# A change to a kernel

A Trainium2 kernel in Tile for eight cores. Each change is traced through the code before it is run; then its result is given, and at the end why.

## The inputs

From the reference program:

~~~python
kernel_name = 'mk_metaformer_d1_conv_nchw768_r4_2f63f2'
_drawn_inputs = setup_float32
def setup_float32(seed: int=0):
    np.random.seed(seed)
    _w = jnp.asarray
    def _rec_inputs():
        import jax
        import jax.numpy as jnp
        _gk = jax.random.key(0)
        x = -0.0002221 + 1 * jax.random.normal(jax.random.fold_in(_gk, 1), (8, 192, 16, 16), jnp.float32)
        return x
    x = _rec_inputs()
    def _L0_conv_setup():
        import jax, jax.numpy as jnp
        import numpy as np
        K = 7
        PAD = K // 2
        EPS = 1e-12
        def _offsets():
            offs = []
            offs += [(i, i) for i in range(K)]
            offs += [(i, K // 2) for i in range(K)]
            offs += [(i, K - 1 - i) for i in range(K)]
            offs += [(K // 2, i) for i in range(K)]
            return offs
        key = jax.random.key(0)
        k1, k2, k3 = jax.random.split(key, 3)
        B, C, H, W = (8, 192, 16, 16)
        OUT_C = 192
        feature = jax.random.normal(k1, (B, C, H, W), dtype=jnp.float32)
        conv_w = jax.random.normal(k2, (OUT_C, C + 4 * K), dtype=jnp.float32) * 0.02
        conv_b = jax.random.normal(k3, (OUT_C,), dtype=jnp.float32) * 0.02
        return {'feature': feature, 'conv_w': conv_w, 'conv_b': conv_b}
    _L0_conv_all = _L0_conv_setup()
    _L0_conv_in = {k: v for k, v in _L0_conv_all.items() if k in ('conv_w', 'conv_b')}
    del _L0_conv_all
    def _L0_ffn_setup():
        import jax, jax.numpy as jnp
        import numpy as np
        E = 8
        TOP_K = 2
        CAP_RATIO = 1.2
        key = jax.random.key(0)
        k1, k2, k3, k4 = jax.random.split(key, 4)
        B, L, D, H = (2, 512, 192, 512)
        x = jax.random.normal(k1, (B, L, D), dtype=jnp.float32)
        Wg = jax.random.normal(k2, (D, E), dtype=jnp.float32) * 0.02
        W1 = jax.random.normal(k3, (E, D, 2 * H), dtype=jnp.float32) * 0.02
        W2 = jax.random.normal(k4, (E, H, D), dtype=jnp.float32) * 0.02
        return {'x': x, 'Wg': Wg, 'W1': W1, 'W2': W2}
    _L0_ffn_all = _L0_ffn_setup()
    _L0_ffn_in = {k: v for k, v in _L0_ffn_all.items() if k in ('Wg', 'W1', 'W2')}
    del _L0_ffn_all
    return {'x': x, 'L0_conv_conv_w': _L0_conv_in['conv_w'], 'L0_conv_conv_b': _L0_conv_in['conv_b'], 'L0_ffn_Wg': _L0_ffn_in['Wg'], 'L0_ffn_W1': _L0_ffn_in['W1'], 'L0_ffn_W2': _L0_ffn_in['W2']}
def setup_float32(seed=0):
    import zlib
    import numpy as np
    out = dict(_drawn_inputs(seed))
    spreads = {}
    factors = {'L0_conv_conv_b': 2.894, 'L0_ffn_Wg': 5.361, 'L0_ffn_W1': 4.639, 'L0_ffn_W2': 4.642}
    for name, (base, spread) in spreads.items():
        noise = np.random.default_rng([zlib.crc32(name.encode()), seed]).standard_normal(out[name].shape)
        drawn = base * np.exp(spread * noise) if base else spread * noise
        out[name] = jnp.asarray(drawn.astype(out[name].dtype))
    for name, factor in factors.items():
        out[name] = (out[name] * factor).astype(out[name].dtype)
    return out
def setup_inputs():
    return {k: jnp.asarray(v).astype(jnp.bfloat16) for k, v in setup_float32(0).items()}
~~~

## The kernel

This version passes the check below. Lines that stand in the diff are not repeated here, as marked.

~~~python
import numpy as np
import concourse.bass as bass
from concourse import mybir
from concourse.libnrt import PhysicalAddress, get_dma_mask_from_physical, logical_to_physical_core_id
F32 = mybir.dt.float32
BF16 = mybir.dt.bfloat16
U32 = mybir.dt.uint32
# ... lines 8 to 13 stand in the diff
PAD = 52
GROUPS = [list(range(8))]
def input_shard_spec():
    return {"x": (("core_a", "core_b", "hbm"), None, None, None)}
def offsets():
    K = 7
    o = [(i, i) for i in range(K)] + [(i, 3) for i in range(K)]
    o += [(i, K - 1 - i) for i in range(K)] + [(3, i) for i in range(K)]
    return [(r - 3, c - 3) for r, c in o]
def valid_table():
    t = np.zeros((128, 2, 28), np.float32)
    for blk in range(2):
        for p in range(128):
            h, w = divmod(blk * 128 + p, 16)
            for k, (dr, dc) in enumerate(offsets()):
                t[p, blk, k] = 0 <= h + dr < 16 and 0 <= w + dc < 16
    return t.reshape(128, 56)
def kernel(tc, ins, outs):
    nc = tc.nc
    x, out = ins["x"], outs[0]
    cw_d, cb_d = ins["L0_conv_conv_w"], ins["L0_conv_conv_b"]
    wg_d, w1_d, w2_d = ins["L0_ffn_Wg"], ins["L0_ffn_W1"], ins["L0_ffn_W2"]
    vt_d = nc.inline_tensor(valid_table(), name="valid_tab")
    with (
# ... lines 38 to 43 stand in the diff
        cw = cp.tile([96, 2, 220], BF16, name="cw")
        nc.scalar.dma_start(cw[:], cw_d.rearrange("(j p) c -> p j c", p=96))
        wcT = cp.tile([29, 192], BF16, name="wcT")
# ... lines 47 to 57 stand in the diff
                                  w1_d[e, :, 512 * hlf:512 * hlf + 512].rearrange("(j p) f -> p j f", p=64))
            b = cp.tile([128, 4, 192], BF16, name=f"w2_{e}")
# ... lines 60 to 301 stand in the diff
~~~

## The check

Each version is built for the chip and then run in the instruction-level simulator with its race detector on. The run must end, and the outputs must be finite and agree with the reference within bounds. A version can fail by a data race, a semaphore race, a deadlock, NaN or inf, wrong values, a read of memory that it has not written, or a refusal by the build. The simulator fills memory that was never written with NaN and refuses most reads of bytes that still belong to an earlier tile. Tile gives a tile its slot at its first write; tiles of one tag take their slots in the order in which the code first writes them, while other ready work may be reordered; a deadlock over slots is found when the kernel is built.

## Change 1, to the kernel above

~~~diff
--- before.py
+++ after.py
@@ -8,6 +8,7 @@
 ALU = mybir.AluOpType
 ACTF = mybir.ActivationFunctionType
 POOL = mybir.EngineType.Pool
+ORDERED = {mybir.EngineType.PE, mybir.EngineType.DVE, mybir.EngineType.Activation}
 B, C, HW = 8, 192, 256
 E, H = 8, 512
 CAP = 307
@@ -38,6 +39,7 @@
         tc.sbuf_pool(name="c", bufs=1) as cp,
         tc.sbuf_pool(name="wk", bufs=3) as wk,
         tc.psum_pool(name="ps", bufs=1) as ps,
+        tc.manual_schedule(engines=ORDERED),
     ):
         xc = cp.tile([96, 2, 256], BF16, name="xc")
         nc.sync.dma_start(xc[:], x[0].rearrange("(j p) h w -> p j (h w)", p=96))
@@ -47,11 +49,8 @@
         nc.sync.dma_start(wcT[28:29, :], cb_d.rearrange("(a c) -> a c", a=1))
         vt = cp.tile([128, 2, 28], F32, name="vt")
         nc.sync.dma_start(vt[:], vt_d[:, :].rearrange("p (b k) -> p b k", b=2))
-        wg = cp.tile([128, 3, 8], BF16, name="wg")
-        for hlf in range(2):
-            nc.sync.dma_start(wg[64 * hlf:64 * hlf + 64], wg_d.rearrange("(j p) e -> p j e", p=64))
         w1, w2 = [], []
-        for e in range(E):
+        def load_expert(e):
             a = cp.tile([128, 3, 512], BF16, name=f"w1_{e}")
             for hlf in range(2):
                 nc.sync.dma_start(a[64 * hlf:64 * hlf + 64],
@@ -60,242 +59,334 @@
             nc.sync.dma_start(b[:], w2_d[e].rearrange("(p b) d -> p b d", b=4))
             w1.append(a)
             w2.append(b)
-        ident = cp.tile([128, 128], BF16, name="ident")
-        nc.gpsimd.memset(ident[:], 1.0)
-        nc.gpsimd.affine_select(ident[:], ident[:], [[-1, 128]], ALU.is_equal, 0.0, base=0, channel_multiplier=1)
+        wg = cp.tile([128, 3, 8], BF16, name="wg")
+        wgl = cp.tile([128, 2, 8], BF16, name="wgl")
+        nc.gpsimd.memset(wgl[:], 0.0)
+        load_expert(0)
+        for hlf in range(2):
+            nc.sync.dma_start(wg[64 * hlf:64 * hlf + 64], wg_d.rearrange("(j p) e -> p j e", p=64))
+        nc.sync.dma_start(wgl[:, 0, :], wg_d[0:128, :])
+        nc.sync.dma_start(wgl[0:64, 1, :], wg_d[128:192, :])
+        for e in range(1, E):
+            load_expert(e)
+        warm = cp.tile([1, 1], F32, name="warm")
+        nc.vector.memset(warm[:], 0.0)
+        nc.scalar.activation(warm[:], warm[:], ACTF.Silu)
+        shift = cp.tile([128, 384], BF16, name="shift")
+        nc.vector.memset(shift[:], 1.0)
+        nc.gpsimd.affine_select(shift[:], shift[:], [[-1, 384]], ALU.is_equal, 0.0, base=128, channel_multiplier=1)
+        ident = shift[:, 128:256]
+        cen = cp.tile([96, 96], BF16, name="cen")
+        nc.vector.tensor_scalar(cen[:], ident[:96, :96], 192.0, -1.0, op0=ALU.mult, op1=ALU.add)
+        neg1 = cp.tile([96, 96], BF16, name="neg1")
+        nc.vector.memset(neg1[:], -1.0)
         ones = cp.tile([128, 128], BF16, name="ones")
         nc.vector.memset(ones[:], 1.0)
+        mh = cp.tile([128, 4], F32, name="mh")
+        nc.vector.memset(mh[:], -0.5)
         prods = cp.tile([96, 13, 2, PAD + 256], BF16, name="prods")
-        nc.gpsimd.memset(prods[:, :, :, 0:PAD], 0.0)
-        nc.gpsimd.memset(prods[:, :, :, PAD + 204:PAD + 256], 0.0)
+        nc.vector.memset(prods[:, :, :, 0:PAD], 0.0)
+        nc.vector.memset(prods[:, :, :, PAD + 204:PAD + 256], 0.0)
         corrT = cp.tile([29, 256], BF16, name="corrT")
-        nc.vector.memset(corrT[:], 1.0)
+        nc.gpsimd.memset(corrT[:], 1.0)
+        lo = cp.tile([128, 2, 256], BF16, name="lo")
+        nc.gpsimd.memset(lo[:, :, 192:256], 0.0)
         tri = cp.tile([128, 128], BF16, name="tri")
         nc.gpsimd.memset(tri[:], 1.0)
         nc.gpsimd.affine_select(tri[:], tri[:], [[1, 128]], ALU.is_ge, 0.0, base=0, channel_multiplier=-1)
         iota8 = cp.tile([128, 8], F32, name="iota8")
         nc.gpsimd.iota(iota8[:], [[1, 8]], base=0, channel_multiplier=0, allow_small_or_imprecise_dtypes=True)
-        below = cp.tile([8, 8, 128], BF16, name="below")
+        below = cp.tile([8, 8], BF16, name="below")
         nc.gpsimd.memset(below[:], 1.0)
-        nc.gpsimd.affine_select(below[:], below[:], [[1, 8], [0, 128]], ALU.is_gt, 0.0, base=0, channel_multiplier=-1)
-        pid = nc.vector.partition_id()
-        lower = cp.tile([8, 1, 128], BF16, name="lower")
-        nc.vector.tensor_copy(lower[:], below[:, bass.ds(pid, 1), :])
-        X = ps.tile([128, 2, 192], F32, name="X", tag="m0")
+        nc.gpsimd.affine_select(below[:], below[:], [[1, 8]], ALU.is_gt, 0.0, base=0, channel_multiplier=-1)
+        cps = ps.tile([96, 2, 256], F32, name="cps", tag="g", bufs=3)
+        for j in range(2):
+            for i in range(2):
+                nc.tensor.matmul(cps[:, j, :], (cen if i == j else neg1)[:], xc[:, i, :], start=(i == 0), stop=(i == 1))
+        X = ps.tile([128, 2, 192], F32, name="X", tag="g", bufs=3)
         for blk in range(2):
             for j in range(2):
                 nc.tensor.matmul(X[:, blk, 96 * j:96 * j + 96], xc[:, j, 128 * blk:128 * blk + 128], ident[:96, :96],
                                  start=(blk + j == 0), stop=True, skip_group_check=True)
-        st = wk.tile([128, 2, 6], F32, name="st")
-        mv = cp.tile([128, 2, 2], F32, name="mv")
-        for blk in range(2):
-            nc.vector.bn_stats(st[:, blk, :], X[:, blk, :])
-            nc.vector.bn_aggr(mv[:, blk, :], st[:, blk, :])
-        m, var = mv[:, :, 0:1], mv[:, :, 1:2]
-        mh = cp.tile([128, 2, 1], F32, name="mh")
-        nc.gpsimd.memset(mh[:], -0.5)
-        r = cp.tile([128, 2, 1], F32, name="r")
-        q = cp.tile([128, 2, 1], F32, name="q")
-        nc.vector.tensor_scalar(q[:], var, 192.0, None, op0=ALU.mult)
-        nc.vector.tensor_scalar(r[:], var, 1e-6, None, op0=ALU.add)
-        nc.gpsimd.tensor_tensor(q[:], q[:], mh[:], ALU.pow)
-        nc.gpsimd.tensor_tensor(r[:], r[:], mh[:], ALU.pow)
-        nc.vector.scalar_tensor_tensor(q[:], r[:], 1e12, q[:], ALU.mult, ALU.min)
-        negr = cp.tile([128, 2, 1], F32, name="negr")
-        nc.gpsimd.tensor_scalar(negr[:], r[:], -1.0, None, op0=ALU.mult)
-        ft = cp.tile([128, 2, 192], BF16, name="ft")
-        for blk in range(2):
-            nc.vector.tensor_scalar(ft[:, blk, :], X[:, blk, :], mv[:, blk, 0:1], q[:, blk, :],
-                                    op0=ALU.subtract, op1=ALU.mult)
-        fT = ps.tile([96, 2, 256], BF16, name="fT", tag="g", bufs=2)
-        for blk in range(2):
-            for j in range(2):
-                nc.tensor.transpose(fT[:, j, 128 * blk:128 * blk + 128], ft[:, blk, 96 * j:96 * j + 96], ident[:])
-        fc = cp.tile([96, 2, 256], BF16, name="fc")
-        nc.vector.tensor_copy(fc[:], fT[:])
+        cc_ = cp.tile([96, 2, 256], BF16, name="cc_")
+        nc.scalar.mul(cc_[:, 0, :], cps[:, 0, :], 1.0 / 192)
+        nc.vector.tensor_scalar(cc_[:, 1, :], cps[:, 1, :], 1.0 / 192, None, op0=ALU.mult)
         WT = cp.tile([96, 2, 192], BF16, name="WT")
         wps = ps.tile([96, 2, 192], BF16, name="wps", tag="u", bufs=2)
         for oj in range(2):
             for j in range(2):
                 nc.tensor.transpose(wps[:, j, 96 * oj:96 * oj + 96], cw[:, oj, 96 * j:96 * j + 96], ident[:96, :96])
-        nc.scalar.copy(WT[:], wps[:])
         wcps = ps.tile([28, 192], BF16, name="wcps", tag="u", bufs=2)
         for oj in range(2):
             nc.tensor.transpose(wcps[:, 96 * oj:96 * oj + 96], cw[:, oj, 192:220], ident[:96, :96])
-        nc.scalar.copy(wcT[0:28, :], wcps[:])
-        wsp = ps.tile([128, 192], F32, name="wsp", tag="y", bufs=2)
-        for j in range(2):
-            nc.tensor.matmul(wsp[:], ones[:96, :], WT[:, j, :], start=(j == 0), stop=(j == 1))
-        ws = cp.tile([128, 192], F32, name="ws")
-        nc.scalar.copy(ws[:], wsp[:])
-        WX = ps.tile([128, 2, 192], F32, name="WX", tag="y", bufs=2)
-        for blk in range(2):
-            for j in range(2):
-                nc.tensor.matmul(WX[:, blk, :], xc[:, j, 128 * blk:128 * blk + 128], WT[:, j, :],
-                                 start=(j == 0), stop=(j == 1))
-        corr = ps.tile([128, 2, 28], F32, name="corr", tag="m1")
+        corr = ps.tile([128, 2, 28], F32, name="corr", tag="y0")
+        R0 = ps.tile([128, 2], F32, name="R0", tag="m")
         def window(k, n0, j):
             return prods[:, k, j, PAD + n0:PAD + n0 + 128]
-        nc.scalar.activation(prods[:, 12, :, PAD:PAD + 256], fc[:], ACTF.Square)
-        for blk in range(2):
-            for j in range(2):
-                nc.tensor.matmul(corr[:, blk, 3:28:7], window(12, 128 * blk, j), ones[:96, 0:4],
+        nc.scalar.activation(prods[:, 12, :, PAD:PAD + 256], cps[:], ACTF.Square, scale=1.0 / 192)
+        for blk in range(2):
+            for j in range(2):
+                nc.tensor.matmul(R0[:, blk:blk + 1], window(12, 128 * blk, j), ones[:96, 0:1],
                                  start=(j == 0), stop=(j == 1))
+        nc.scalar.copy(WT[:], wps[:])
+        nc.scalar.copy(wcT[0:28, :], wcps[:])
         offs = offsets()
-        half = [(o, dr * 16 + dc) for o, (dr, dc) in enumerate(offs) if dr * 16 + dc > 0]
+        flat = [dr * 16 + dc for dr, dc in offs]
+        half = [(o, s) for o, s in enumerate(flat) if s > 0]
         index = {dd: o for o, dd in enumerate(offs)}
-        for k, (o, s) in enumerate(half):
+        pooled = {2, 5}
+        def product(k):
+            o, s = half[k]
+            eng = nc.gpsimd if k in pooled else nc.vector
+            eng.tensor_tensor(prods[:, k, :, PAD:PAD + 256 - s], cc_[:, :, 0:256 - s], cc_[:, :, s:256], ALU.mult)
+        def product_sums(k):
+            o, s = half[k]
             neg = index[(-offs[o][0], -offs[o][1])]
-            eng = nc.gpsimd if k % 4 == 3 else nc.vector
-            eng.tensor_tensor(prods[:, k, :, PAD:PAD + 256 - s], fc[:, :, 0:256 - s], fc[:, :, s:256], ALU.mult)
             for blk in range(2):
                 for col, n0 in ((o, 128 * blk), (neg, 128 * blk - s)):
                     for j in range(2):
                         nc.tensor.matmul(corr[:, blk, col:col + 1], window(k, n0, j), ones[:96, 0:1],
                                          start=(j == 0), stop=(j == 1))
+        order = [k for k in range(12) if k not in pooled]
+        product(2)
+        for k in order[:3]:
+            product(k)
+            product_sums(k)
+        pw = cp.tile([128, 2, 2], F32, name="pw")
+        rq = cp.tile([128, 2, 2], F32, name="rq")
+        nc.vector.tensor_scalar(pw[:, 0, :], R0[:], 1.0 / 192, 1e-6, op0=ALU.mult, op1=ALU.add)
+        nc.vector.tensor_copy(pw[:, 1, :], R0[:])
+        nc.gpsimd.tensor_tensor(rq[:].rearrange("p a b -> p (a b)"), pw[:].rearrange("p a b -> p (a b)"), mh[:],
+                                ALU.pow)
+        product(5)
+        r = rq[:, 0, :]
+        for k in order[3:6]:
+            product(k)
+            product_sums(k)
+        q = cp.tile([128, 2, 1], F32, name="q")
+        nc.vector.scalar_tensor_tensor(q[:, :, 0], r, 1e12, rq[:, 1, :], ALU.mult, ALU.min)
+        qq = cp.tile([128, 2, 2], BF16, name="qq")
+        nc.vector.tensor_copy(qq[:, 0, :], q[:, :, 0])
+        nc.vector.tensor_tensor(qq[:, 1, :], q[:, :, 0], qq[:, 0, :], ALU.subtract)
+        WC = ps.tile([128, 2, 192], F32, name="WC", tag="g", bufs=3)
+        for blk in range(2):
+            for j in range(2):
+                nc.tensor.matmul(WC[:, blk, :], cc_[:, j, 128 * blk:128 * blk + 128], WT[:, j, :],
+                                 start=(j == 0), stop=(j == 1))
+        qs = ps.tile([128, 28, 2, 2], F32, name="qs", tag="y1")
+        for o, s in enumerate(flat):
+            nc.tensor.matmul(qs[:, o], shift[:, 128 + s:256 + s], qq[:], start=True, stop=(s == 0),
+                             skip_group_check=True)
+            if s > 0:
+                nc.tensor.matmul(qs[:, o, :, 0], shift[:, s:128 + s], qq[:, :, 1], start=False, stop=True,
+                                 skip_group_check=True)
+            elif s < 0:
+                nc.tensor.matmul(qs[:, o, :, 1], shift[:, 256 + s:384 + s], qq[:, :, 0], start=False, stop=True,
+                                 skip_group_check=True)
+        for k in order[6:]:
+            product(k)
+            product_sums(k)
+        for k in sorted(pooled):
+            product_sums(k)
+        qh = cp.tile([128, 2, 28], F32, name="qh")
+        nc.vector.tensor_copy(qh[:], qs[:, :, 0, :].rearrange("p o b -> p b o"))
+        nc.vector.tensor_tensor(qh[:], qh[:], qs[:, :, 1, :].rearrange("p o b -> p b o"), ALU.add)
+        nc.vector.tensor_tensor(qh[:], qh[:], vt[:], ALU.mult)
+        nc.vector.tensor_tensor(qh[:], qh[:], q[:].to_broadcast([128, 2, 28]), ALU.mult)
+        for col in range(3, 28, 7):
+            nc.scalar.copy(corr[:, :, col], R0[:])
         corrm = cp.tile([128, 2, 28], BF16, name="corrm")
-        nc.vector.tensor_tensor(corrm[:], corr[:], vt[:], ALU.mult)
-        cT = ps.tile([28, 256], BF16, name="cT", tag="g", bufs=2)
-        for blk in range(2):
-            nc.tensor.transpose(cT[:, 128 * blk:128 * blk + 128], corrm[:, blk, :], ident[:])
-        nc.scalar.copy(corrT[0:28, :], cT[:])
+        nc.vector.tensor_tensor(corrm[:], corr[:], qh[:], ALU.mult)
+        cT = ps.tile([28, 256], BF16, name="cT", tag="m")
+        for blk in range(2):
+            nc.tensor.transpose(cT[:, 128 * blk:128 * blk + 128], corrm[:, blk, :], ident)
+        nc.vector.tensor_copy(corrT[0:28, :], cT[:])
         for blk in range(2):
             nc.tensor.matmul(X[:, blk, :], corrT[:, 128 * blk:128 * blk + 128], wcT[:], start=False, stop=True,
                              skip_group_check=True)
-        t = cp.tile([128, 2, 192], F32, name="t")
         acc = cp.tile([128, 2, 192], F32, name="acc")
-        for blk in range(2):
-            nc.vector.scalar_tensor_tensor(t[:, blk, :], ws[:], mv[:, blk, 0:1], WX[:, blk, :], ALU.mult, ALU.subtract)
-        for blk in range(2):
-            nc.vector.scalar_tensor_tensor(acc[:, blk, :], t[:, blk, :], negr[:, blk, :], X[:, blk, :],
-                                           ALU.mult, ALU.add)
-        st2 = cp.tile([128, 2, 6], F32, name="st2")
-        mv2 = cp.tile([128, 2, 2], F32, name="mv2")
-        for blk in range(2):
-            nc.vector.bn_stats(st2[:, blk, :], acc[:, blk, :])
-            nc.vector.bn_aggr(mv2[:, blk, :], st2[:, blk, :])
+        st = cp.tile([128, 2, 6], F32, name="st")
+        mv = cp.tile([128, 2, 2], F32, name="mv")
         r2 = cp.tile([128, 2, 1], F32, name="r2")
-        nc.vector.tensor_scalar(r2[:], mv2[:, :, 1:2], 1e-5, None, op0=ALU.add)
-        nc.gpsimd.tensor_tensor(r2[:], r2[:], mh[:], ALU.pow)
+        nmr = cp.tile([128, 2, 1], F32, name="nmr")
         xln = cp.tile([128, 2, 192], F32, name="xln")
         hh = cp.tile([128, 2, 3, 2, 64], BF16, name="hh")
-        hl = cp.tile([128, 2, 3, 2, 64], BF16, name="hl")
-        for blk in range(2):
-            nc.vector.tensor_scalar(xln[:, blk, :], acc[:, blk, :], mv2[:, blk, 0:1], r2[:, blk, :],
+        xT = cp.tile([128, 3, 256], BF16, name="xT")
+        lT = cp.tile([128, 2, 256], BF16, name="lT")
+        for blk in range(2):
+            nc.vector.scalar_tensor_tensor(acc[:, blk, :], WC[:, blk, :], rq[:, 0, blk:blk + 1], X[:, blk, :],
+                                           ALU.mult, ALU.add)
+            nc.vector.bn_stats(st[:, blk, :], acc[:, blk, :])
+            nc.vector.bn_aggr(mv[:, blk, :], st[:, blk, :])
+            nc.vector.tensor_scalar(r2[:, blk, :], mv[:, blk, 1:2], 1e-5, None, op0=ALU.add)
+            nc.gpsimd.tensor_tensor(r2[:, blk, :], r2[:, blk, :], mh[:, 0:1], ALU.pow)
+        for blk in range(2):
+            nc.vector.tensor_scalar(hh[:, blk], acc[:, blk, :].rearrange("p (j a c) -> p j a c", j=3, a=1)
+                                    .to_broadcast([128, 3, 2, 64]), mv[:, blk, 0:1], r2[:, blk, :],
                                     op0=ALU.subtract, op1=ALU.mult)
-            xv = xln[:, blk, :].rearrange("p (j c) -> p j c", j=3)
-            for k in range(2):
-                nc.scalar.copy(hh[:, blk, :, k, :], xv)
-            nc.gpsimd.tensor_copy(hl[:, blk, :, 0, :], xv)
-            nc.vector.tensor_tensor(hl[:, blk, :, 1, :], xv, hl[:, blk, :, 0, :], ALU.subtract)
-        xTp = ps.tile([128, 3, 256], BF16, name="xTp", tag="g", bufs=2)
-        lTp = ps.tile([128, 3, 256], BF16, name="lTp", tag="g", bufs=2)
-        for src, dst in ((hh, xTp), (hl, lTp)):
-            for blk in range(2):
-                for j in range(3):
-                    nc.tensor.transpose(dst[:, j, 128 * blk:128 * blk + 128],
-                                        src[:, blk, j].rearrange("p a c -> p (a c)"), ident[:])
-        xT = cp.tile([128, 3, 256], BF16, name="xT")
-        nc.vector.tensor_copy(xT[:], xTp[:])
-        lT = cp.tile([128, 3, 256], BF16, name="lT")
-        nc.scalar.copy(lT[:], lTp[:])
-        lg = ps.tile([128, 2, 8], F32, name="lg", tag="m1")
-        for blk in range(2):
+            nc.vector.scalar_tensor_tensor(nmr[:, blk, :], mv[:, blk, 0:1], -1.0, r2[:, blk, :], ALU.mult, ALU.mult)
+            nc.scalar.activation(xln[:, blk, :], acc[:, blk, :], ACTF.Identity, bias=nmr[:, blk, :],
+                                 scale=r2[:, blk, :])
+        def to_channels(blk):
+            cols = slice(128 * blk, 128 * blk + 128)
+            xTp = ps.tile([128, 3, 128], BF16, name="xTp", tag="u", bufs=2)
             for j in range(3):
-                nc.tensor.matmul(lg[:, blk, :], lT[:, j, 128 * blk:128 * blk + 128], wg[:, j, :],
-                                 start=(j == 0), stop=(j == 2))
+                nc.tensor.transpose(xTp[:, j, :], hh[:, blk, j].rearrange("p a c -> p (a c)"), ident)
+            nc.vector.tensor_copy(xT[:, :, cols], xTp[:])
+            nc.vector.tensor_tensor(lo[:, blk, 0:192].rearrange("p (j c) -> p j c", j=3),
+                                    xln[:, blk, :].rearrange("p (j c) -> p j c", j=3), hh[:, blk, :, 0, :],
+                                    ALU.subtract)
+            lTp = ps.tile([128, 2, 128], BF16, name="lTp", tag="m")
+            for j in range(2):
+                nc.tensor.transpose(lTp[:, j, :], lo[:, blk, 128 * j:128 * j + 128], ident)
+            nc.scalar.copy(lT[:, :, cols], lTp[:])
         lgs = cp.tile([128, 2, 8], F32, name="lgs")
-        nc.vector.tensor_copy(lgs[:], lg[:])
         mx = cp.tile([128, 2, 8], F32, name="mx")
         mi = cp.tile([128, 2, 8], U32, name="mi")
-        for blk in range(2):
-            nc.vector.max(mx[:, blk, :], lgs[:, blk, :])
-            nc.vector.max_index(mi[:, blk, :], mx[:, blk, :], lgs[:, blk, :])
         mif = cp.tile([128, 2, 2, 1], F32, name="mif")
-        nc.vector.tensor_copy(mif[:].rearrange("p b k o -> p b (k o)"), mi[:, :, 0:2])
         oh = cp.tile([128, 4, 8], BF16, name="oh")
-        nc.vector.tensor_tensor(oh[:], iota8[:].unsqueeze(1).to_broadcast([128, 4, 8]),
-                                mif[:].rearrange("p b k o -> p (b k) o").to_broadcast([128, 4, 8]), ALU.is_equal)
         ohv = oh[:].rearrange("p (b k) e -> p b (k e)", b=2)
-        cntp = ps.tile([1, 16], F32, name="cntp", tag="y", bufs=2)
-        for blk in range(2):
-            nc.tensor.matmul(cntp[:], ones[:, 0:1], ohv[:, blk, :], start=(blk == 0), stop=(blk == 1))
         mine = cp.tile([1, 16], BF16, name="mine")
-        nc.vector.tensor_copy(mine[:], cntp[:])
         every = cp.tile([8, 16], BF16, name="every")
-        with tc.collective(replica_groups=GROUPS, shared_outs=[every[:]], sems=1, stream="cnt") as cc:
-            (recv,) = cc.sems
-            inc = cc.remote_dma_broadcast_einops(every[:], mine[:], remote_sem=recv, repeat="R p f -> S (R p) f")
-            cc.wait_inc(recv, inc, acquire=[every[:]])
-        dd = cp.tile([128, 2, 1], F32, name="dd")
-        nc.vector.tensor_tensor(dd[:], mx[:, :, 0:1], mx[:, :, 1:2], ALU.subtract)
-        th = cp.tile([128, 2, 1], F32, name="th")
-        nc.scalar.activation(th[:], dd[:], ACTF.Tanh, scale=0.5)
-        w12 = cp.tile([128, 2, 2, 1], F32, name="w12")
-        nc.vector.tensor_scalar(w12[:, :, 0, :], th[:], 0.5, 0.5, op0=ALU.mult, op1=ALU.add)
-        nc.vector.tensor_scalar(w12[:, :, 1, :], th[:], -0.5, 0.5, op0=ALU.mult, op1=ALU.add)
+        lower = cp.tile([8, 1, 128], BF16, name="lower")
         ohw = cp.tile([128, 4, 8], F32, name="ohw")
-        nc.vector.tensor_tensor(ohw[:], oh[:], w12[:].rearrange("p b k o -> p (b k) o").to_broadcast([128, 4, 8]),
-                                ALU.mult)
-        pos = ps.tile([128, 2, 16], F32, name="pos", tag="m1")
-        for blk in range(2):
-            nc.tensor.matmul(pos[:, blk, :], tri[:], ohv[:, blk, :], start=True, stop=False)
-            if blk:
-                nc.tensor.matmul(pos[:, blk, :], ones[:], ohv[:, 0, :], start=False, stop=False)
-            nc.tensor.matmul(pos[:, blk, :], lower[:, 0, :], every[:], start=False, stop=True)
-        kw = cp.tile([128, 2, 16], F32, name="kw")
-        nc.vector.scalar_tensor_tensor(kw[:], pos[:], float(CAP), ohw[:].rearrange("p (b k) e -> p b (k e)", b=2),
-                                       ALU.is_le, ALU.mult)
         wt = cp.tile([128, 2, 8], F32, name="wt")
-        nc.vector.tensor_tensor(wt[:], kw[:, :, 0:8], kw[:, :, 8:16], ALU.add)
+        nc.vector.tensor_scalar(wg[:], wg[:], 0.5, None, op0=ALU.mult)
+        def logits():
+            lg = ps.tile([128, 2, 8], F32, name="lg", tag="y1")
+            for blk in range(2):
+                cols = slice(128 * blk, 128 * blk + 128)
+                for j in range(3):
+                    nc.tensor.matmul(lg[:, blk, :], xT[:, j, cols], wg[:, j, :], start=(j == 0), stop=False)
+                for j in range(2):
+                    nc.tensor.matmul(lg[:, blk, :], lT[:, j, cols], wgl[:, j, :], start=False, stop=(j == 1))
+            return lg
+        def route(lg):
+            nc.vector.tensor_copy(lgs[:], lg[:])
+            for blk in range(2):
+                nc.vector.max(mx[:, blk, :], lgs[:, blk, :])
+                nc.vector.max_index(mi[:, blk, :], mx[:, blk, :], lgs[:, blk, :])
+            nc.vector.tensor_copy(mif[:].rearrange("p b k o -> p b (k o)"), mi[:, :, 0:2])
+            nc.vector.tensor_tensor(oh[:], iota8[:].unsqueeze(1).to_broadcast([128, 4, 8]),
+                                    mif[:].rearrange("p b k o -> p (b k) o").to_broadcast([128, 4, 8]), ALU.is_equal)
+        def counts():
+            cntp = ps.tile([1, 16], F32, name="cntp", tag="m")
+            for blk in range(2):
+                nc.tensor.matmul(cntp[:], ones[:, 0:1], ohv[:, blk, :], start=(blk == 0), stop=(blk == 1))
+            nc.vector.tensor_copy(mine[:], cntp[:])
+            with tc.collective(replica_groups=GROUPS, shared_outs=[every[:]], sems=1, stream="cnt") as cc:
+                (recv,) = cc.sems
+                inc = cc.remote_dma_broadcast_einops(every[:], mine[:], remote_sem=recv, repeat="R p f -> S (R p) f")
+                cc.wait_inc(recv, inc, acquire=[every[:]])
+            pid = nc.gpsimd.partition_id()
+            nc.gpsimd.tensor_copy(lower[:], below[:, bass.ds(pid, 1)].unsqueeze(2).to_broadcast([8, 1, 128]))
+        def route_weights():
+            dd = cp.tile([128, 2, 1], F32, name="dd")
+            nc.vector.tensor_tensor(dd[:], mx[:, :, 0:1], mx[:, :, 1:2], ALU.subtract)
+            th = cp.tile([128, 2, 1], F32, name="th")
+            nc.scalar.activation(th[:], dd[:], ACTF.Tanh, scale=0.5)
+            w12 = cp.tile([128, 2, 2, 1], F32, name="w12")
+            nc.vector.tensor_scalar(w12[:, :, 0, :], th[:], 0.5, 0.5, op0=ALU.mult, op1=ALU.add)
+            nc.vector.tensor_scalar(w12[:, :, 1, :], th[:], -0.5, 0.5, op0=ALU.mult, op1=ALU.add)
+            nc.vector.tensor_tensor(ohw[:], oh[:], w12[:].rearrange("p b k o -> p (b k) o").to_broadcast([128, 4, 8]),
+                                    ALU.mult)
+        def capacity():
+            pos = ps.tile([128, 2, 16], F32, name="pos", tag="m")
+            for blk in range(2):
+                nc.tensor.matmul(pos[:, blk, :], tri[:], ohv[:, blk, :], start=True, stop=False)
+                if blk:
+                    nc.tensor.matmul(pos[:, blk, :], ones[:], ohv[:, 0, :], start=False, stop=False)
+                nc.tensor.matmul(pos[:, blk, :], lower[:, 0, :], every[:], start=False, stop=True)
+            kw = cp.tile([128, 2, 16], F32, name="kw")
+            nc.vector.scalar_tensor_tensor(kw[:], pos[:], float(CAP), ohw[:].rearrange("p (b k) e -> p b (k e)", b=2),
+                                           ALU.is_le, ALU.mult)
+            nc.vector.tensor_tensor(wt[:], kw[:, :, 0:8], kw[:, :, 8:16], ALU.add)
         fin = cp.tile([128, 2, 192], BF16, name="fin")
-        for e in range(E):
-            act = wk.tile([128, 4, 256], BF16, name="act", tag="act", bufs=3)
-            for pr in range(2):
-                g = ps.tile([128, 2, 256], F32, name="g", tag="g", bufs=2)
-                u = ps.tile([128, 2, 256], F32, name="u", tag="u", bufs=2)
-                for i in range(2):
-                    hb = 2 * pr + i
-                    for j in range(3):
-                        for hlf, dst in ((0, g), (1, u)):
-                            pp = slice(64 * hlf, 64 * hlf + 64)
-                            nc.tensor.matmul(dst[:, i, :], w1[e][pp, j, hb:512:4], xT[pp, j, :],
-                                             start=(j == 0), stop=(j == 2), tile_position=(64 * hlf, 0))
-                sg = wk.tile([128, 2, 256], BF16, name="sg", tag="sg", bufs=3)
-                nc.scalar.activation(sg[:], u[:], ACTF.Silu)
-                nc.vector.tensor_tensor(act[:, 2 * pr:2 * pr + 2, :], g[:], sg[:], ALU.mult)
-            y2 = ps.tile([128, 2, 192], F32, name="y2", tag="y", bufs=2)
-            for blk in range(2):
-                for hb in range(4):
-                    nc.tensor.matmul(y2[:, blk, :], act[:, hb, 128 * blk:128 * blk + 128], w2[e][:, hb, :],
-                                     start=(hb == 0), stop=(hb == 3))
+        oT = cp.tile([96, 2, 256], BF16, name="oT")
+        land = cp.tile([96, 8, 2, 256], BF16, name="land")
+        gu, acts = {}, {}
+        ybank = {}
+        def up(s):
+            e, blk = s % E, s // E
+            g = ps.tile([128, 4, 128], F32, name="g", tag="g", bufs=3)
+            u = ps.tile([128, 4, 128], F32, name="u", tag="u", bufs=2)
+            gu[s] = g, u
+            for hb in range(4):
+                for j in range(3):
+                    for hlf, dst in ((1, u), (0, g)):
+                        pp = slice(64 * hlf, 64 * hlf + 64)
+                        nc.tensor.matmul(dst[:, hb, :], w1[e][pp, j, hb:512:4], xT[pp, j, 128 * blk:128 * blk + 128],
+                                         start=(j == 0), stop=(j == 2), tile_position=(64 * hlf, 0))
+        def gate(s):
+            g, u = gu.pop(s)
+            sg = wk.tile([128, 4, 128], BF16, name="sg", tag="sg", bufs=3)
+            nc.scalar.activation(sg[:], u[:], ACTF.Silu)
+            acts[s] = wk.tile([128, 4, 128], BF16, name="act", tag="act", bufs=4)
+            nc.vector.tensor_tensor(acts[s][:], g[:], sg[:], ALU.mult)
+        def down(s):
+            act = acts.pop(s)
+            if s < 2:
+                ybank[s] = ps.tile([128, 2, 256], F32, name=f"yb{s}", tag=f"y{s}")
+            y = ybank[s % 2][:, (s // 2) % 2, 0:192]
+            for hb in range(4):
+                nc.tensor.matmul(y, act[:, hb, :], w2[s % E][:, hb, :], start=(hb == 0), stop=(hb == 3))
+        def combine(s):
+            e, blk = s % E, s // E
+            y = ybank[s % 2][:, (s // 2) % 2, 0:192]
             dst = fin if e == E - 1 else acc
-            for blk in range(2):
-                nc.vector.scalar_tensor_tensor(dst[:, blk, :], y2[:, blk, :], wt[:, blk, e:e + 1], acc[:, blk, :],
-                                               ALU.mult, ALU.add)
-        oTp = ps.tile([96, 2, 256], BF16, name="oTp", tag="m0")
-        for blk in range(2):
-            for j in range(2):
-                nc.tensor.transpose(oTp[:, j, 128 * blk:128 * blk + 128], fin[:, blk, 96 * j:96 * j + 96], ident[:])
-        oT = cp.tile([96, 2, 256], BF16, name="oT")
-        nc.vector.tensor_copy(oT[:], oTp[:])
-        land = cp.tile([96, 8, 2, 256], BF16, name="land")
-        with tc.collective(replica_groups=GROUPS, shared_outs=[land[:]], sems=1, stream="out") as cc:
-            (recv,) = cc.sems
-            ov = out.rearrange("b (j p) h w -> p b j (h w)", p=96)
-            for arm in tc.SwitchCoreId([POOL, mybir.EngineType.SP], n=128):
-                rank = arm.logical % 8
-                root = logical_to_physical_core_id(arm.logical - rank, arm.node_id_4)
-                pa = PhysicalAddress.from_phys(root, node_id=arm.node_id_4)
-                mask = get_dma_mask_from_physical(arm.pa.phys, root)
-                if rank:
-                    cc.remote_dma(land[:, rank], oT[:], remote_sem=recv, pid=pa.pnc, routing_id=pa.rid,
-                                  dma_engine_mask=mask)
-                else:
-                    cc.wait_entry_barrier(synchronizes=[land[:]])
-                    n = sum(get_dma_mask_from_physical(
-                        logical_to_physical_core_id(arm.logical + k, arm.node_id_4), root).bit_count()
-                        for k in range(1, 8))
-                    nc.sync.dma_start(ov[:, 0], oT[:])
-                    cc.wait_inc(recv, n, acquire=[land[:]])
-                    nc.sync.dma_start(ov[:, 1:8], land[:, 1:8])
+            nc.vector.scalar_tensor_tensor(dst[:, blk, :], y, wt[:, blk, e:e + 1], acc[:, blk, :], ALU.mult, ALU.add)
+        def give(blk):
+            cols = slice(128 * blk, 128 * blk + 128)
+            oTp = ps.tile([96, 2, 128], BF16, name="oTp", tag="m")
+            for j in range(2):
+                nc.tensor.transpose(oTp[:, j, :], fin[:, blk, 96 * j:96 * j + 96], ident)
+            nc.vector.tensor_copy(oT[:, :, cols], oTp[:])
+            with tc.collective(replica_groups=GROUPS, shared_outs=[land[:, :, :, cols]], sems=1, stream=f"out{blk}") as cc:
+                (recv,) = cc.sems
+                ov = out.rearrange("b (j p) h w -> p b j (h w)", p=96)
+                for arm in tc.SwitchCoreId([POOL, mybir.EngineType.SP], n=128):
+                    rank = arm.logical % 8
+                    root = logical_to_physical_core_id(arm.logical - rank, arm.node_id_4)
+                    pa = PhysicalAddress.from_phys(root, node_id=arm.node_id_4)
+                    mask = get_dma_mask_from_physical(arm.pa.phys, root)
+                    if rank:
+                        cc.remote_dma(land[:, rank, :, cols], oT[:, :, cols], remote_sem=recv, pid=pa.pnc,
+                                      routing_id=pa.rid, dma_engine_mask=mask)
+                    else:
+                        cc.wait_entry_barrier(synchronizes=[land[:, :, :, cols]])
+                        n = sum(get_dma_mask_from_physical(
+                            logical_to_physical_core_id(arm.logical + k, arm.node_id_4), root).bit_count()
+                            for k in range(1, 8))
+                        nc.sync.dma_start(ov[:, 0, :, cols], oT[:, :, cols])
+                        cc.wait_inc(recv, n, acquire=[land[:, :, :, cols]])
+                        nc.sync.dma_start(ov[:, 1:8, :, cols], land[:, 1:8, :, cols])
+        to_channels(0)
+        up(0)
+        to_channels(1)
+        lg = logits()
+        route(lg)
+        up(1)
+        counts()
+        gate(0)
+        gate(1)
+        route_weights()
+        steps = 2 * E
+        done = 0
+        for s in range(2, steps + 4, 2):
+            for k in (s, s + 1):
+                if k < steps:
+                    up(k)
+                    gate(k)
+            for k in (s - 2, s - 1):
+                if k < steps:
+                    down(k)
+            if s == 4:
+                capacity()
+            if s >= 4:
+                last = min(s, steps)
+                while done < last:
+                    combine(done)
+                    done += 1
+                    if done == E:
+                        give(0)
+        give(1)
~~~

### Trace

1. Hunks in order.
   - `ORDERED` and `tc.manual_schedule(engines=ORDERED)`: PE, DVE and Activation follow code order.
   - Loads: `load_expert`, new `wgl` [128,2,8], `wg` loaded after expert 0.
   - Constants: `shift` [128,384] with `ident` as a slice of it, `cen`, `neg1`, `mh` [128,4], `lo`, `below` [8,8].
   - Front: `cps`, `cc_`, `R0`, `qq`, `qs`, `qh`, `WC` replace `ft`, `fT`, `ws`, `WX`.
   - Norm and routing: broadcast `hh`, `xln` on ScalarE, `lo`/`lT`, halved `wg`.
   - Experts: half-block steps `up`/`gate`/`down`/`combine`, banks `y0` and `y1`.
   - Output: two collectives, `out0` and `out1`, on column halves of `land`.

2. PSUM space. The tags are g with 3 slots, u with 2, and y0, y1, m with 1 each, so 8 banks in all. The largest tiles, `cps` [96,2,256], `g` and `u` [128,4,128] and `yb` [128,2,256], are 2048 bytes of fp32 each, which is one bank. It fits exactly.

3. Centring. `cen` is 192·I − 1, so its values are 191 and −1, both exact in bf16. `cps[:, j]` sums `cen` on its own half and −1 on the other half: 192x minus the channel sum. Scaled by 1/192 this is x − mean. The start for j=1 clears only bits, and j=0 is already complete. `R0` sums the squares and equals 192·var; `pw` holds var+1e-6 and 192·var, and `pow` with −0.5 gives the old r and q.

4. Are the shift matrices right? `affine_select` keeps 128 + p − i = 0, so `shift[p, p+128]` is 1 and `ident` is the identity. With lhsT `shift[:, 128+s:256+s]`, the one is at p = m+s. For s=51 the second matmul uses `shift[:, 51:179]`, so p = m+51−128, from block 1 into output block 0. For s=−51, `shift[:, 205:333]` gives p = m−51+128, from block 0 into block 1. Each start sets the bits of its four columns on every partition, and its partner follows directly with `start=False`, so it adds. The next o clears bits, not data. Correct.

5. Is every column of `corr` written? `half` has 12 positive shifts, each giving `o` and `neg`: 24 columns. Columns 3, 10, 17 and 24 come from `nc.scalar.copy(corr[:, :, col], R0[:])`, fp32 to a different bank. All 28 are covered. The windows start at PAD−51 = 1 at the lowest. The zero tail starts at PAD+204, and the shortest product ends at PAD+205, so no gap is left. `corrm` multiplies by q[n]·q[n+s]·valid, matching normalised products. The VectorE operations here take one PSUM input each.

6. X keeps its accumulation. Only X's first matmul has a start, and the bank belongs to X until `acc` reads it; the `corrT` matmuls therefore add. `acc` = r·WC + X is algebraically the old expression. The difference is that `cc_` is rounded to bf16, where the old code used exact `xc`; that gives an error of a few 1e-4 in `acc`, to be weighed below.

7. Tag g under fixed order. First writes: `cps`, X, WC, g0, g1, g2. g0 needs the `cps` readers, which are early; g1 needs X's two readers, g2 needs WC's. All of these precede `up(0)` in the DVE and Activation streams. g3 needs `gate(0)`, which precedes `up(3)` in code.

8. Tag u. The order is `wps`, `wcps`, `xTp`(0), u0, `xTp`(1), u1, u2. `xTp`(1) reuses the slot of `xTp`(0), whose copy is earlier; u1 follows the copy of `xTp`(1); u2 follows `gate(0)`. Tag m runs `R0`, `cT`, `lTp` twice, `cntp`, `pos`, `oTp` twice; `R0`'s last reader is the corr copy, which is before `cT`. y0 runs `corr`, `yb0`; y1 runs `qs`, `lg`, `yb1`. No reader is placed after its successor's write in a way that closes a cycle.

9. Expert loop.
   - s=2: `up`/`gate` 2 and 3, `down` 0 and 1.
   - s=4: `up`/`gate` 4 and 5, `down` 2 and 3, `capacity`, `combine` 0 to 3.
   - s=8: `down` 6 and 7, `combine` 6 and 7, then done=8 and `give(0)`.
   - s=16: `down` 14 and 15, `combine` to 16. At s=18 nothing remains.

   `down(4)` rewrites half 0 of `yb0` after `combine(0)`. `act` has four live at most: 0 to 3 at s=2, and `down(0)` precedes `gate(4)`.

10. Could `combine` read a `yb` bank while PE writes its other half? `combine(0)` reads `yb0` half 0 and `down(4)` comes later, while `down(2)` precedes it. The two engines share one tensor's bank, and the dependency tracking serialises same-bank pairs of two engines. Starts clear bits only, and each group of four matmuls is contiguous, so finished halves keep their data.

11. Row tiles in `up`: u receives only rows 64–127 and g only rows 0–63. They sit in separate banks, as the Trainium skill's tiling rule for row tiles requires.

12. Logits. `hh` duplicates the high part along the a axis, and `wg` is duplicated and halved exactly, so `xT`·`wg` is hi·Wg. `lo` is contiguous over channels, with 192–255 zeroed; `wgl` holds rows 0–127 and 128–191, the rest zeroed before its DMAs. The sum is hi + lo, as before. The broadcast read for `hh` is three free dims [3,2,64], within a four-dimensional layout.

13. Routing. `below[p,i]` is one for p<i; column `pid`, broadcast to 128, gives the same `lower`. GpSimd touches only SBUF in `lower`, `rq`, `r2` and the pooled products. `pos` waits for `every`; PE has already issued work ahead and every core does the same. `wt` precedes all `combine` calls.

14. Output. `give(0)` and `give(1)` use disjoint columns of `fin`, `oT` and `land`, and separate streams with their own `recv`. `n` counts mask bits as before, for one DMA per sender per stream. `ov[:, 1:8, :, cols]` and `land[:, 1:8, :, cols]` both merge b and j into 14, since the step of b is twice that of j. The root waits before reading `land[:, 1:8]`. The two switches hold only Pool and SP work, so compute engines need not stop. The builder's handling of a sliced `shared_outs` is not visible in the code, a residual doubt.

15. Numeric weight. The few 1e-4 from step 6 can flip perhaps one near-tied expert choice among 2048 tokens, and one flip shifts a capacity position. That is a small disturbance against a bounded check, though not nil.

16. No certain fault was found. The riskiest new access is the split output through `land[:, :, :, cols]`, closed by the per-stream `cc.wait_inc(recv, n, acquire=[land[:, :, :, cols]])`; next comes bf16 `cc_` feeding the routing. The forecast is a pass.

Verdict before the run: it passes the check (chance of passing: 77 in 100).

### Result

The version was refused by the build.

~~~text
AssertionError: scalar_tensor_tensor: in0 and in1 cannot both be in PSUM; an instruction reads at most one non-scalar input from PSUM (copy one to SBUF first)
~~~

## Trying a fix

The message says that a `scalar_tensor_tensor` has both tensor inputs in PSUM, where one is allowed. The line is the new `acc` computation: in0 is `WC[:, blk, :]` and in1 is `X[:, blk, :]`, both tiles of `ps`; `rq` is only the pointer scalar. The old line read `t` from SBUF beside `X`; the change put `WC` in its place. Step 6 checked only the algebra. One operand must be in SBUF before `acc`. `WC` suits: its sums end early and have no other reader, while `X` still gains the `corrT` matmuls. An fp32 copy keeps the values. The other printed calls of this kind, in `q`, `nmr`, `kw` and `combine`, have at most one PSUM tensor, as do the `tensor_tensor` calls on `qs`, `corr` and `g`.

~~~diff
--- before.py
+++ after.py
@@ -174,4 +174,6 @@
                 nc.tensor.matmul(WC[:, blk, :], cc_[:, j, 128 * blk:128 * blk + 128], WT[:, j, :],
                                  start=(j == 0), stop=(j == 1))
+        wcs = cp.tile([128, 2, 192], F32, name="wcs")
+        nc.scalar.copy(wcs[:], WC[:])
         qs = ps.tile([128, 28, 2, 2], F32, name="qs", tag="y1")
         for o, s in enumerate(flat):
@@ -215,5 +217,5 @@
         lT = cp.tile([128, 2, 256], BF16, name="lT")
         for blk in range(2):
-            nc.vector.scalar_tensor_tensor(acc[:, blk, :], WC[:, blk, :], rq[:, 0, blk:blk + 1], X[:, blk, :],
+            nc.vector.scalar_tensor_tensor(acc[:, blk, :], wcs[:, blk, :], rq[:, 0, blk:blk + 1], X[:, blk, :],
                                            ALU.mult, ALU.add)
             nc.vector.bn_stats(st[:, blk, :], acc[:, blk, :])
~~~

`acc` now reads `wcs` from SBUF and only `X` from PSUM. The ScalarE copy follows the `WC` matmuls and precedes the `corr` copies in code, so it closes no cycle, and it releases the g slot before the g tiles of `up` need it. It costs 1536 bytes per partition. The refusal came at build, so later faults may be hidden: the sliced `shared_outs`, a race in the two output streams, or expert choices flipped by bf16 `cc_`. A pass is more likely than not. Chance of passing: 70 in 100.

The patched version was refused by the build.

~~~text
AssertionError: expected contiguous dims after the partition dim: ap=[[512, 96], [256, 2], [1, 128]]
~~~

### A second try, on top of the first

The first fault is gone; another that it hid now shows. The message wants contiguous dims after the partition dim, but its ap has rows of 128 elements at a step of 256, under a partition step of 512. That is `oT[:, :, cols]` of the [96, 2, 256] tile, which the change made the source of `cc.remote_dma`; the old code sent the whole `oT[:]`. Its destination `land[:, rank, :, cols]` has the same gap, and `land[:, :, :, cols]` in `shared_outs` and `acquire` is sliced likewise. A repair must keep the two output streams but give each half gapless memory. Separate `oT` and `land` tiles per block, 128 columns wide, do so for source, destination and shared range, and let `shared_outs` name a whole tile again. Only the copies to `ov` keep `cols`.

~~~diff
--- before.py
+++ after.py
@@ -305,6 +305,4 @@
             nc.vector.tensor_tensor(wt[:], kw[:, :, 0:8], kw[:, :, 8:16], ALU.add)
         fin = cp.tile([128, 2, 192], BF16, name="fin")
-        oT = cp.tile([96, 2, 256], BF16, name="oT")
-        land = cp.tile([96, 8, 2, 256], BF16, name="land")
         gu, acts = {}, {}
         ybank = {}
@@ -340,9 +338,11 @@
         def give(blk):
             cols = slice(128 * blk, 128 * blk + 128)
+            oT = cp.tile([96, 2, 128], BF16, name=f"oT{blk}")
+            land = cp.tile([96, 8, 2, 128], BF16, name=f"land{blk}")
             oTp = ps.tile([96, 2, 128], BF16, name="oTp", tag="m")
             for j in range(2):
                 nc.tensor.transpose(oTp[:, j, :], fin[:, blk, 96 * j:96 * j + 96], ident)
-            nc.vector.tensor_copy(oT[:, :, cols], oTp[:])
-            with tc.collective(replica_groups=GROUPS, shared_outs=[land[:, :, :, cols]], sems=1, stream=f"out{blk}") as cc:
+            nc.vector.tensor_copy(oT[:], oTp[:])
+            with tc.collective(replica_groups=GROUPS, shared_outs=[land[:]], sems=1, stream=f"out{blk}") as cc:
                 (recv,) = cc.sems
                 ov = out.rearrange("b (j p) h w -> p b j (h w)", p=96)
@@ -353,14 +353,14 @@
                     mask = get_dma_mask_from_physical(arm.pa.phys, root)
                     if rank:
-                        cc.remote_dma(land[:, rank, :, cols], oT[:, :, cols], remote_sem=recv, pid=pa.pnc,
+                        cc.remote_dma(land[:, rank], oT[:], remote_sem=recv, pid=pa.pnc,
                                       routing_id=pa.rid, dma_engine_mask=mask)
                     else:
-                        cc.wait_entry_barrier(synchronizes=[land[:, :, :, cols]])
+                        cc.wait_entry_barrier(synchronizes=[land[:]])
                         n = sum(get_dma_mask_from_physical(
                             logical_to_physical_core_id(arm.logical + k, arm.node_id_4), root).bit_count()
                             for k in range(1, 8))
-                        nc.sync.dma_start(ov[:, 0, :, cols], oT[:, :, cols])
-                        cc.wait_inc(recv, n, acquire=[land[:, :, :, cols]])
-                        nc.sync.dma_start(ov[:, 1:8, :, cols], land[:, 1:8, :, cols])
+                        nc.sync.dma_start(ov[:, 0, :, cols], oT[:])
+                        cc.wait_inc(recv, n, acquire=[land[:]])
+                        nc.sync.dma_start(ov[:, 1:8, :, cols], land[:, 1:8])
         to_channels(0)
         up(0)
~~~

Each remote source is now 256 adjacent elements per partition and each destination the matching run at `rank`, so the ap check should hold. The two halves total the same bytes as before, and each stream has its own tiles and `recv`. Risks left: the build had not reached the rest, the two switches may meet an ordering rule or race not seen yet, and the bf16 `cc_` may flip near-tied experts. These keep the chance moderate. Chance of passing: 71 in 100.

The patched version passed the check.

The run confirms that both build refusals are gone and that simulator and race detector accept the rest; nothing was run on a chip. The patch cures both faults. It gives up reading `WC` directly and the single `oT` and `land` tiles, but keeps both output streams. A block axis ahead of `rank` and `j` in one tile was another possible mend. Whether sliced `shared_outs` or `acquire` alone would be refused remains unproven.

## Why change 1 failed

Two rules of the build decide the case. A VectorE instruction may take at most one tensor input from PSUM, and a pointer scalar does not count; the PSUM page of the Trainium skill states this limit too. Before the change, `t`, an SBUF tile made from `ws` and `WX`, kept the combining line within it.

The second rule is that the elements which `cc.remote_dma` takes from each partition must lie without gaps. The message names no call: its ap fits `oT[:, :, cols]`, and plain DMAs are free of the rule. The old code sent the whole `oT[:]`, which met it.

The trace in hindsight. Step 16 is wrong: it found no certain fault and forecast a pass, while two forms in the code could not be built. Step 5's "The VectorE operations here take one PSUM input each." holds in the sense of at most one (the two multiplications of `qh` by `vt` and by `q` take none), but the same count was not made for the `acc` line. Step 6 visited that line for its algebra, "`acc` = r·WC + X is algebraically the old expression", and did not ask where `WC` and `X` live. Step 7 listed both as tenants of PSUM tag g, so the facts were already on the page. Comparing the removed line's first input, `t` from `cp.tile`, with the new one, `WC` from `ps.tile`, would have shown it.

Step 14 looked at the sliced output. It merged dims for the final copies to `ov` and doubted the sliced `shared_outs`, but it did not lay out the bytes of the remote source `oT[:, :, cols]`. The first refusal hid that fault, because the `acc` line is reached before `give`.

To carry over. When a rewrite drops an SBUF intermediate and feeds a matmul result straight into a two-tensor VectorE instruction, find the pool of each tensor input; the build accepts at most one from PSUM. When it splits a `cc.remote_dma` by columns, write out the steps of the slice: the elements taken from each partition must be contiguous, so give each part its own tile or an outer axis.
